# In-place projection in one two-half feature buffer, with three large product slots, graded first-tile chunks and unrolled SP, PE and ACT programs

A Trainium2 kernel in raw Bass, reviewed for correctness before it was run.

## The reference

~~~python
import numpy as np
import jax
import jax.numpy as jnp
def _softmax(x, axis=-1):
    return jax.nn.softmax(x, axis=axis)
def _gelu(x):
    return jax.nn.gelu(x, approximate=True)
def _silu(x):
    return jax.nn.silu(x)
def _sigmoid(x):
    return jax.nn.sigmoid(x)
def _layernorm(x, axis=-1, eps=1e-05):
    m = jnp.mean(x, axis=axis, keepdims=True)
    v = jnp.var(x, axis=axis, keepdims=True)
    return (x - m) / jnp.sqrt(v + eps)
def _scatter_add(tgt, idx, src, axis=0):
    return tgt.at[idx].add(src)
def _segment_sum(src, seg, n):
    return jax.ops.segment_sum(src, seg, n)
kernel_name = 'mk_rec_standalone_d1_rec_r8_252215'
def setup_inputs(seed: int=0):
    np.random.seed(seed)
    _w = jnp.asarray
    def _rec_inputs():
        import jax
        import jax.numpy as jnp
        _rk = jax.random.key(seed)
        r_x = -0.000123307 + 1.00004 * jax.random.normal(jax.random.fold_in(_rk, 1), (512, 40, 128), jnp.float32)
        return r_x
    r_x = _rec_inputs()
    def _L0_rec_setup():
        import jax, jax.numpy as jnp
        import numpy as np
        NUM_FEAT = 40
        EMBED_DIM = 128
        BATCH = 256
        _I, _J = np.triu_indices(NUM_FEAT, k=1)
        PAIR_I = jnp.asarray(_I, dtype=jnp.int32)
        PAIR_J = jnp.asarray(_J, dtype=jnp.int32)
        key = jax.random.key(seed)
        k1, k2 = jax.random.split(key)
        x = jax.random.normal(k1, (BATCH, NUM_FEAT, EMBED_DIM), dtype=jnp.float32)
        W = jax.random.normal(k2, (EMBED_DIM, EMBED_DIM), dtype=jnp.float32) * (1.0 / np.sqrt(EMBED_DIM))
        return {'x': x, 'W': W}
    _L0_rec_all = _L0_rec_setup()
    _L0_rec_in = {k: v for k, v in _L0_rec_all.items() if k in ('W',)}
    del _L0_rec_all
    return {'r_x': r_x, 'L0_rec_W': _L0_rec_in['W']}
def reference(r_x, L0_rec_W):
    import jax
    import jax.numpy as jnp
    def _L0_rec_ref(x, W):
        import jax, jax.numpy as jnp
        import numpy as np
        NUM_FEAT = 40
        EMBED_DIM = 128
        BATCH = 256
        _I, _J = np.triu_indices(NUM_FEAT, k=1)
        PAIR_I = jnp.asarray(_I, dtype=jnp.int32)
        PAIR_J = jnp.asarray(_J, dtype=jnp.int32)
        proj = jnp.einsum('bnd,ed->bne', x, W)
        out = proj[:, PAIR_I, :] * proj[:, PAIR_J, :]
        return out
    y = _L0_rec_ref(r_x, L0_rec_W)
    return y
_drawn_inputs = setup_inputs
def setup_inputs(seed=0):
    import zlib
    import numpy as np
    out = dict(_drawn_inputs(seed))
    spreads = {}
    factors = {}
    for name, (base, spread) in spreads.items():
        noise = np.random.default_rng([zlib.crc32(name.encode()), seed]).standard_normal(out[name].shape)
        drawn = base * np.exp(spread * noise) if base else spread * noise
        out[name] = jnp.asarray(drawn.astype(out[name].dtype))
    for name, factor in factors.items():
        out[name] = (out[name] * factor).astype(out[name].dtype)
    return out
~~~

## The kernel before

This version passed the check below.

~~~python
import numpy as np
import concourse.bass as bass
from concourse import mybir
from contextlib import ExitStack
P = 128
FEATURES = 40
DIM = 128
PAIRS = FEATURES * (FEATURES - 1) // 2
FIRST_PAIR = [i * (FEATURES - 1) - i * (i - 1) // 2 for i in range(FEATURES)]
LOAD_FEATURES = 4
LOADS = FEATURES // LOAD_FEATURES
GROUP = 2
BANK_FEATURES = 2048 // (4 * DIM)
GROUPS = FEATURES // GROUP
GROUPS_PER_LOAD = LOAD_FEATURES // GROUP
CHUNK = 39
CHUNKS = PAIRS // CHUNK
SLOTS = 5
ROUNDS = CHUNKS // SLOTS
assert LOADS * LOAD_FEATURES == FEATURES and GROUPS * GROUP == FEATURES
assert CHUNKS * CHUNK == PAIRS and ROUNDS * SLOTS == CHUNKS and GROUPS % 2 == 0
assert GROUP <= BANK_FEATURES and LOAD_FEATURES % GROUP == 0
def load_range(load):
    return FEATURES - (load + 1) * LOAD_FEATURES, FEATURES - load * LOAD_FEATURES
def group_range(group):
    return FEATURES - (group + 1) * GROUP, FEATURES - group * GROUP
def chunk_range(chunk):
    return PAIRS - (chunk + 1) * CHUNK, PAIRS - chunk * CHUNK
def chunk_rows(chunk):
    low, high = chunk_range(chunk)
    rows = []
    for i in reversed(range(FEATURES - 1)):
        a, b = max(low, FIRST_PAIR[i]), min(high, FIRST_PAIR[i + 1])
        if a < b:
            rows.append((i, i + 1 + a - FIRST_PAIR[i], b - a, a - low))
    return rows
def group_of(i):
    return (FEATURES - 1 - i) // GROUP
def groups_for(chunk):
    return group_of(chunk_rows(chunk)[-1][0]) + 1 if chunk >= 0 else 0
def pairwise_products(nc, x, w, out):
    fp32 = mybir.dt.float32
    ALU = mybir.AluOpType
    tiles = x.shape[0] // P
    assert x.shape[0] == tiles * P and tiles % 2 == 0 and tiles >= 4
    with ExitStack() as ctx:
        def sbuf(name, shape):
            return ctx.enter_context(nc.sbuf_tensor(name, shape, fp32))
        def psum(name, shape):
            return ctx.enter_context(nc.psum_tensor(name, shape, fp32))
        def sem(name):
            return ctx.enter_context(nc.semaphore(name))
        x_in = [sbuf(f"x_in{h}", [P, FEATURES, DIM]) for h in range(2)]
        proj = sbuf("proj", [P, 2, FEATURES, DIM])
        products = [sbuf(f"products{s}", [P, CHUNK, DIM]) for s in range(SLOTS)]
        x_turned = [sbuf(f"x_turned{k}", [DIM, GROUP, P]) for k in range(2)]
        w_in = sbuf("w_in", [DIM, DIM])
        w_turned = sbuf("w_turned", [DIM, DIM])
        identity = sbuf("identity", [P, P])
        turned_ps = [psum(f"turned_ps{k}", [DIM, BANK_FEATURES, P]) for k in range(2)]
        proj_ps = [psum(f"proj_ps{k}", [P, BANK_FEATURES, DIM]) for k in range(2)]
        w_ps = psum("w_ps", [DIM, DIM])
        w_loaded = sem("w_loaded")
        x_loaded = [[sem(f"x_loaded{half}_{k}") for k in range(LOADS)] for half in range(2)]
        identity_zeroed = sem("identity_zeroed")
        identity_made = sem("identity_made")
        w_in_ps = sem("w_in_ps")
        w_ready = sem("w_ready")
        group_turned = sem("group_turned")
        x_turned_ready = sem("x_turned_ready")
        group_projected = sem("group_projected")
        proj_ready = sem("proj_ready")
        chunk_ready = sem("chunk_ready")
        proj_free = sem("proj_free")
        stored = [sem(f"stored{s}") for s in range(SLOTS)]
        block = ctx.enter_context(nc.Block())
        @block.sync
        def _(sp):
            for half in range(2):
                for load in range(LOADS):
                    a, b = load_range(load)
                    sp.dma_start(x_in[half][:, a:b, :],
                                 x[half * P:(half + 1) * P, a:b, :]).then_inc(x_loaded[half][load], 16)
            with sp.Fori(0, tiles) as tile:
                for chunk in range(CHUNKS):
                    a, b = chunk_range(chunk)
                    sp.wait_ge(chunk_ready, tile * CHUNKS + (chunk + 1))
                    sp.nop(nofuse=True)
                    sp.dma_start(out[bass.ds(tile * P, P), a:b, :],
                                 products[chunk % SLOTS][:, :, :]).then_inc(stored[chunk % SLOTS], 16)
            for slot in range(SLOTS):
                sp.wait_ge(stored[slot], 16 * tiles * ROUNDS)
        @block.gpsimd
        def _(pool):
            pool.memset(identity[:, :], 0.0).then_inc(identity_zeroed, 1)
            pool.wait_ge(identity_zeroed, 1)
            pool.affine_select(out=identity[:, :], in_=identity[:, :], compare_op=ALU.not_equal, fill=1.0,
                               base=0, pattern=[[-1, P]], channel_multiplier=1).then_inc(identity_made, 1)
        @block.tensor
        def _(pe):
            pe.wait_ge(identity_made, 1)
            pe.wait_ge(w_loaded, 16)
            pe.transpose(w_ps[:, :], w_in[:, :], identity[:, :]).then_inc(w_in_ps, 1)
            pe.wait_ge(w_ready, 1)
            def turn(pair, half, group):
                if group % GROUPS_PER_LOAD == 0:
                    pe.wait_ge(x_loaded[half][group // GROUPS_PER_LOAD], 16 * pair + 16)
                a, b = group_range(group)
                for n in range(a, b):
                    last = pe.transpose(turned_ps[group % 2][:, n - a, :], x_in[half][:, n, :], identity[:, :])
                last.then_inc(group_turned, 1)
            def project(pair, half, group):
                before = pair * 2 * GROUPS + half * GROUPS
                pe.wait_ge(x_turned_ready, before + (group + 1))
                if group >= 2:
                    pe.wait_ge(proj_ready, before + (group - 1))
                for k in range(GROUP):
                    last = pe.matmul(proj_ps[group % 2][:, k, :], x_turned[group % 2][:, k, :], w_turned[:, :],
                                     start=True, stop=True)
                last.then_inc(group_projected, 1)
            with pe.Fori(0, tiles // 2) as pair:
                for half in range(2):
                    turn(pair, half, 0)
                    for group in range(1, GROUPS):
                        turn(pair, half, group)
                        project(pair, half, group - 1)
                    project(pair, half, GROUPS - 1)
                    pe.wait_ge(proj_ready, pair * 2 * GROUPS + (half + 1) * GROUPS)
        @block.scalar
        def _(act):
            act.dma_start(w_in[:, :], w).then_inc(w_loaded, 16)
            act.wait_ge(w_in_ps, 1)
            act.copy(w_turned[:, :], w_ps[:, :]).then_inc(w_ready, 1)
            def carry_turned(pair, half, group):
                act.wait_ge(group_turned, pair * 2 * GROUPS + (half * GROUPS + group + 1))
                act.copy(x_turned[group % 2][:, :, :], turned_ps[group % 2][:, 0:GROUP, :]).then_inc(x_turned_ready, 1)
            def load_ahead(pair, half, load):
                a, b = load_range(load)
                act.dma_start(x_in[half][:, a:b, :],
                              x[bass.ds(pair * 2 * P + (half + 2) * P, P), a:b, :]).then_inc(x_loaded[half][load], 16)
            def carry_projected(pair, half, group):
                a, b = group_range(group)
                act.wait_ge(group_projected, pair * 2 * GROUPS + (half * GROUPS + group + 1))
                act.copy(proj[:, half, a:b, :], proj_ps[group % 2][:, 0:GROUP, :]).then_inc(proj_ready, 1)
            def carry_tile(pair, half, loads):
                act.wait_ge(proj_free, pair * 2 + (half + 1))
                carry_turned(pair, half, 0)
                for group in range(1, GROUPS):
                    carry_turned(pair, half, group)
                    if loads and group % GROUPS_PER_LOAD == GROUPS_PER_LOAD - 1:
                        load_ahead(pair, half, group // GROUPS_PER_LOAD)
                    carry_projected(pair, half, group - 1)
                carry_projected(pair, half, GROUPS - 1)
            with act.Fori(0, tiles // 2 - 1) as pair:
                for half in range(2):
                    carry_tile(pair, half, loads=True)
            for half in range(2):
                carry_tile(tiles // 2 - 1, half, loads=False)
        @block.vector
        def _(dve):
            def multiply_chunk(tile, chunk):
                slot = chunk % SLOTS
                first_group = groups_for(chunk - 1)
                for i, j, count, place in chunk_rows(chunk):
                    group = group_of(i)
                    if group >= first_group:
                        first_group = group + 1
                        dve.wait_ge(proj_ready, tile * GROUPS + (group + 1))
                    last = dve.tensor_tensor(
                        products[slot][:, place:place + count, :],
                        proj[:, tile % 2, i:i + 1, :].broadcast_to([P, count, DIM]),
                        proj[:, tile % 2, j:j + count, :], ALU.mult)
                last.then_inc(chunk_ready, 1)
            def give_back(tile):
                dve.wait_ge(chunk_ready, tile * CHUNKS + CHUNKS)
                dve.sem_inc(proj_free, 1)
            dve.sem_inc(proj_free, 2)
            for chunk in range(CHUNKS):
                if chunk >= SLOTS:
                    dve.wait_ge(stored[chunk % SLOTS], 16 * (chunk // SLOTS))
                multiply_chunk(0, chunk)
            give_back(0)
            with dve.Fori(1, tiles) as tile:
                for chunk in range(CHUNKS):
                    dve.wait_ge(stored[chunk % SLOTS], 16 * ROUNDS * tile + 16 * (chunk // SLOTS))
                    multiply_chunk(tile, chunk)
                give_back(tile)
_INS = ["r_x", "L0_rec_W"]
def kernel(**inputs):
    import concourse.bacc as _bacc
    from concourse.bass_utils import run_bass_kernel_spmd as _run
    nc = _bacc.Bacc("TRN2", target_bir_lowering=False, num_devices=1)
    arrays, args = {}, []
    for name in _INS:
        a = np.ascontiguousarray(inputs[name])
        arrays[f"in_{name}_dram"] = a
        args.append(nc.dram_tensor(f"in_{name}_dram", a.shape, mybir.dt.from_np(a.dtype), kind="ExternalInput").ap())
    shape = (inputs["r_x"].shape[0], PAIRS, DIM)
    args.append(nc.dram_tensor("out_dram", shape, mybir.dt.float32, kind="ExternalOutput").ap())
    pairwise_products(nc, *args)
    r = _run(nc, [arrays], core_ids=[0])
    return r.results[0]["out_dram"]
~~~

## The change

The kernel projects each batch tile's 40 features by W and writes all 780 pairwise products. This version drops the separate input buffer: `feats` receives raw x, PE transposes it, and ACT writes the projection back over the same features. The freed space goes to three product slots of up to 87 pairs, so stores become larger. The first tile uses growing chunks so that stores start early, and SP reloads a half once that half's products are finished.

~~~diff
--- before.py
+++ after.py
@@ -6,63 +6,64 @@
 FEATURES = 40
 DIM = 128
 PAIRS = FEATURES * (FEATURES - 1) // 2
 FIRST_PAIR = [i * (FEATURES - 1) - i * (i - 1) // 2 for i in range(FEATURES)]
-LOAD_FEATURES = 4
-LOADS = FEATURES // LOAD_FEATURES
 GROUP = 2
 BANK_FEATURES = 2048 // (4 * DIM)
 GROUPS = FEATURES // GROUP
-GROUPS_PER_LOAD = LOAD_FEATURES // GROUP
-CHUNK = 39
-CHUNKS = PAIRS // CHUNK
-SLOTS = 5
-ROUNDS = CHUNKS // SLOTS
-assert LOADS * LOAD_FEATURES == FEATURES and GROUPS * GROUP == FEATURES
-assert CHUNKS * CHUNK == PAIRS and ROUNDS * SLOTS == CHUNKS and GROUPS % 2 == 0
-assert GROUP <= BANK_FEATURES and LOAD_FEATURES % GROUP == 0
-def load_range(load):
-    return FEATURES - (load + 1) * LOAD_FEATURES, FEATURES - load * LOAD_FEATURES
+FIRST_LOADS = [(36, 40), (28, 36), (0, 28)]
+SLOTS = 3
+FIRST_SIZES = [30, 34, 38, 41, 44, 47, 50, 53, 56, 59, 62, 64, 66, 67, 69]
+SIZES = [87] * 6 + [86] * 3
+SLOT_PAIRS = max(FIRST_SIZES + SIZES)
+FIRST_ROUNDS = len(FIRST_SIZES) // SLOTS
+ROUNDS = len(SIZES) // SLOTS
+assert sum(FIRST_SIZES) == PAIRS and sum(SIZES) == PAIRS
+assert FIRST_ROUNDS * SLOTS == len(FIRST_SIZES) and ROUNDS * SLOTS == len(SIZES)
+assert GROUPS * GROUP == FEATURES and GROUPS % 2 == 0 and GROUP <= BANK_FEATURES
 def group_range(group):
     return FEATURES - (group + 1) * GROUP, FEATURES - group * GROUP
-def chunk_range(chunk):
-    return PAIRS - (chunk + 1) * CHUNK, PAIRS - chunk * CHUNK
-def chunk_rows(chunk):
-    low, high = chunk_range(chunk)
+def group_of(i):
+    return (FEATURES - 1 - i) // GROUP
+def chunk_ranges(sizes):
+    ranges, high = [], PAIRS
+    for size in sizes:
+        ranges.append((high - size, high))
+        high -= size
+    return ranges
+def chunk_rows(low, high):
     rows = []
     for i in reversed(range(FEATURES - 1)):
         a, b = max(low, FIRST_PAIR[i]), min(high, FIRST_PAIR[i + 1])
         if a < b:
             rows.append((i, i + 1 + a - FIRST_PAIR[i], b - a, a - low))
     return rows
-def group_of(i):
-    return (FEATURES - 1 - i) // GROUP
-def groups_for(chunk):
-    return group_of(chunk_rows(chunk)[-1][0]) + 1 if chunk >= 0 else 0
 def pairwise_products(nc, x, w, out):
     fp32 = mybir.dt.float32
     ALU = mybir.AluOpType
     tiles = x.shape[0] // P
     assert x.shape[0] == tiles * P and tiles % 2 == 0 and tiles >= 4
+    first_chunks = chunk_ranges(FIRST_SIZES)
+    chunks = chunk_ranges(SIZES)
     with ExitStack() as ctx:
         def sbuf(name, shape):
             return ctx.enter_context(nc.sbuf_tensor(name, shape, fp32))
         def psum(name, shape):
             return ctx.enter_context(nc.psum_tensor(name, shape, fp32))
         def sem(name):
             return ctx.enter_context(nc.semaphore(name))
-        x_in = [sbuf(f"x_in{h}", [P, FEATURES, DIM]) for h in range(2)]
-        proj = sbuf("proj", [P, 2, FEATURES, DIM])
-        products = [sbuf(f"products{s}", [P, CHUNK, DIM]) for s in range(SLOTS)]
+        feats = sbuf("feats", [P, 2, FEATURES, DIM])
+        products = [sbuf(f"products{s}", [P, SLOT_PAIRS, DIM]) for s in range(SLOTS)]
         x_turned = [sbuf(f"x_turned{k}", [DIM, GROUP, P]) for k in range(2)]
         w_in = sbuf("w_in", [DIM, DIM])
         w_turned = sbuf("w_turned", [DIM, DIM])
         identity = sbuf("identity", [P, P])
         turned_ps = [psum(f"turned_ps{k}", [DIM, BANK_FEATURES, P]) for k in range(2)]
         proj_ps = [psum(f"proj_ps{k}", [P, BANK_FEATURES, DIM]) for k in range(2)]
         w_ps = psum("w_ps", [DIM, DIM])
         w_loaded = sem("w_loaded")
-        x_loaded = [[sem(f"x_loaded{half}_{k}") for k in range(LOADS)] for half in range(2)]
+        first_loaded = [sem(f"first_loaded{k}") for k in range(len(FIRST_LOADS))]
+        tile_loaded = [sem(f"tile_loaded{half}") for half in range(2)]
         identity_zeroed = sem("identity_zeroed")
         identity_made = sem("identity_made")
         w_in_ps = sem("w_in_ps")
         w_ready = sem("w_ready")
@@ -70,122 +71,114 @@
         x_turned_ready = sem("x_turned_ready")
         group_projected = sem("group_projected")
         proj_ready = sem("proj_ready")
         chunk_ready = sem("chunk_ready")
-        proj_free = sem("proj_free")
         stored = [sem(f"stored{s}") for s in range(SLOTS)]
         block = ctx.enter_context(nc.Block())
         @block.sync
         def _(sp):
-            for half in range(2):
-                for load in range(LOADS):
-                    a, b = load_range(load)
-                    sp.dma_start(x_in[half][:, a:b, :],
-                                 x[half * P:(half + 1) * P, a:b, :]).then_inc(x_loaded[half][load], 16)
-            with sp.Fori(0, tiles) as tile:
-                for chunk in range(CHUNKS):
-                    a, b = chunk_range(chunk)
-                    sp.wait_ge(chunk_ready, tile * CHUNKS + (chunk + 1))
-                    sp.nop(nofuse=True)
-                    sp.dma_start(out[bass.ds(tile * P, P), a:b, :],
-                                 products[chunk % SLOTS][:, :, :]).then_inc(stored[chunk % SLOTS], 16)
+            for k, (a, b) in enumerate(FIRST_LOADS):
+                sp.dma_start(feats[:, 0, a:b, :], x[0:P, a:b, :]).then_inc(first_loaded[k], 16)
+            sp.dma_start(feats[:, 1, :, :], x[P:2 * P, :, :]).then_inc(tile_loaded[1], 16)
+            done = 0
+            for tile in range(tiles):
+                for k, (a, b) in enumerate(first_chunks if tile == 0 else chunks):
+                    done += 1
+                    sp.wait_ge(chunk_ready, done)
+                    sp.dma_start(out[tile * P:(tile + 1) * P, a:b, :],
+                                 products[k % SLOTS][:, 0:b - a, :]).then_inc(stored[k % SLOTS], 16)
+                if tile + 2 < tiles:
+                    sp.dma_start(feats[:, tile % 2, :, :],
+                                 x[(tile + 2) * P:(tile + 3) * P, :, :]).then_inc(tile_loaded[tile % 2], 16)
             for slot in range(SLOTS):
-                sp.wait_ge(stored[slot], 16 * tiles * ROUNDS)
+                sp.wait_ge(stored[slot], 16 * (FIRST_ROUNDS + (tiles - 1) * ROUNDS))
         @block.gpsimd
         def _(pool):
             pool.memset(identity[:, :], 0.0).then_inc(identity_zeroed, 1)
             pool.wait_ge(identity_zeroed, 1)
             pool.affine_select(out=identity[:, :], in_=identity[:, :], compare_op=ALU.not_equal, fill=1.0,
                                base=0, pattern=[[-1, P]], channel_multiplier=1).then_inc(identity_made, 1)
         @block.tensor
         def _(pe):
-            pe.wait_ge(identity_made, 1)
-            pe.wait_ge(w_loaded, 16)
-            pe.transpose(w_ps[:, :], w_in[:, :], identity[:, :]).then_inc(w_in_ps, 1)
-            pe.wait_ge(w_ready, 1)
-            def turn(pair, half, group):
-                if group % GROUPS_PER_LOAD == 0:
-                    pe.wait_ge(x_loaded[half][group // GROUPS_PER_LOAD], 16 * pair + 16)
+            def turn(half, group):
                 a, b = group_range(group)
                 for n in range(a, b):
-                    last = pe.transpose(turned_ps[group % 2][:, n - a, :], x_in[half][:, n, :], identity[:, :])
+                    last = pe.transpose(turned_ps[group % 2][:, n - a, :], feats[:, half, n, :], identity[:, :])
                 last.then_inc(group_turned, 1)
-            def project(pair, half, group):
-                before = pair * 2 * GROUPS + half * GROUPS
+            def project(before, group):
                 pe.wait_ge(x_turned_ready, before + (group + 1))
                 if group >= 2:
                     pe.wait_ge(proj_ready, before + (group - 1))
                 for k in range(GROUP):
                     last = pe.matmul(proj_ps[group % 2][:, k, :], x_turned[group % 2][:, k, :], w_turned[:, :],
                                      start=True, stop=True)
                 last.then_inc(group_projected, 1)
-            with pe.Fori(0, tiles // 2) as pair:
-                for half in range(2):
-                    turn(pair, half, 0)
-                    for group in range(1, GROUPS):
-                        turn(pair, half, group)
-                        project(pair, half, group - 1)
-                    project(pair, half, GROUPS - 1)
-                    pe.wait_ge(proj_ready, pair * 2 * GROUPS + (half + 1) * GROUPS)
+            def last_banks_left(before):
+                pe.wait_ge(proj_ready, before + GROUPS)
+            pe.wait_ge(identity_made, 1)
+            pe.wait_ge(w_loaded, 16)
+            pe.transpose(w_ps[:, :], w_in[:, :], identity[:, :]).then_inc(w_in_ps, 1)
+            starts = {group_of(b - 1): k for k, (a, b) in enumerate(FIRST_LOADS)}
+            pe.wait_ge(first_loaded[0], 16)
+            turn(0, 0)
+            pe.wait_ge(w_ready, 1)
+            for group in range(1, GROUPS):
+                if group in starts:
+                    pe.wait_ge(first_loaded[starts[group]], 16)
+                turn(0, group)
+                project(0, group - 1)
+            project(0, GROUPS - 1)
+            last_banks_left(0)
+            for tile in range(1, tiles):
+                pe.wait_ge(tile_loaded[tile % 2], 16 * ((tile + 1) // 2) if tile % 2 else 16 * (tile // 2))
+                turn(tile % 2, 0)
+                for group in range(1, GROUPS):
+                    turn(tile % 2, group)
+                    project(tile * GROUPS, group - 1)
+                project(tile * GROUPS, GROUPS - 1)
+                last_banks_left(tile * GROUPS)
         @block.scalar
         def _(act):
             act.dma_start(w_in[:, :], w).then_inc(w_loaded, 16)
             act.wait_ge(w_in_ps, 1)
             act.copy(w_turned[:, :], w_ps[:, :]).then_inc(w_ready, 1)
-            def carry_turned(pair, half, group):
-                act.wait_ge(group_turned, pair * 2 * GROUPS + (half * GROUPS + group + 1))
+            def carry_turned(tile, group):
+                act.wait_ge(group_turned, tile * GROUPS + group + 1)
                 act.copy(x_turned[group % 2][:, :, :], turned_ps[group % 2][:, 0:GROUP, :]).then_inc(x_turned_ready, 1)
-            def load_ahead(pair, half, load):
-                a, b = load_range(load)
-                act.dma_start(x_in[half][:, a:b, :],
-                              x[bass.ds(pair * 2 * P + (half + 2) * P, P), a:b, :]).then_inc(x_loaded[half][load], 16)
-            def carry_projected(pair, half, group):
+            def carry_projected(tile, group):
                 a, b = group_range(group)
-                act.wait_ge(group_projected, pair * 2 * GROUPS + (half * GROUPS + group + 1))
-                act.copy(proj[:, half, a:b, :], proj_ps[group % 2][:, 0:GROUP, :]).then_inc(proj_ready, 1)
-            def carry_tile(pair, half, loads):
-                act.wait_ge(proj_free, pair * 2 + (half + 1))
-                carry_turned(pair, half, 0)
+                act.wait_ge(group_projected, tile * GROUPS + group + 1)
+                act.copy(feats[:, tile % 2, a:b, :], proj_ps[group % 2][:, 0:GROUP, :]).then_inc(proj_ready, 1)
+            for tile in range(tiles):
+                carry_turned(tile, 0)
                 for group in range(1, GROUPS):
-                    carry_turned(pair, half, group)
-                    if loads and group % GROUPS_PER_LOAD == GROUPS_PER_LOAD - 1:
-                        load_ahead(pair, half, group // GROUPS_PER_LOAD)
-                    carry_projected(pair, half, group - 1)
-                carry_projected(pair, half, GROUPS - 1)
-            with act.Fori(0, tiles // 2 - 1) as pair:
-                for half in range(2):
-                    carry_tile(pair, half, loads=True)
-            for half in range(2):
-                carry_tile(tiles // 2 - 1, half, loads=False)
+                    carry_turned(tile, group)
+                    carry_projected(tile, group - 1)
+                carry_projected(tile, GROUPS - 1)
         @block.vector
         def _(dve):
-            def multiply_chunk(tile, chunk):
-                slot = chunk % SLOTS
-                first_group = groups_for(chunk - 1)
-                for i, j, count, place in chunk_rows(chunk):
-                    group = group_of(i)
-                    if group >= first_group:
-                        first_group = group + 1
-                        dve.wait_ge(proj_ready, tile * GROUPS + (group + 1))
+            def multiply_chunk(tile, k, low, high, seen):
+                for i, j, count, place in chunk_rows(low, high):
+                    if group_of(i) >= seen:
+                        seen = group_of(i) + 1
+                        dve.wait_ge(proj_ready, tile * GROUPS + seen)
                     last = dve.tensor_tensor(
-                        products[slot][:, place:place + count, :],
-                        proj[:, tile % 2, i:i + 1, :].broadcast_to([P, count, DIM]),
-                        proj[:, tile % 2, j:j + count, :], ALU.mult)
+                        products[k % SLOTS][:, place:place + count, :],
+                        feats[:, tile % 2, i:i + 1, :].broadcast_to([P, count, DIM]),
+                        feats[:, tile % 2, j:j + count, :], ALU.mult)
                 last.then_inc(chunk_ready, 1)
-            def give_back(tile):
-                dve.wait_ge(chunk_ready, tile * CHUNKS + CHUNKS)
-                dve.sem_inc(proj_free, 1)
-            dve.sem_inc(proj_free, 2)
-            for chunk in range(CHUNKS):
-                if chunk >= SLOTS:
-                    dve.wait_ge(stored[chunk % SLOTS], 16 * (chunk // SLOTS))
-                multiply_chunk(0, chunk)
-            give_back(0)
+                return seen
+            seen = 0
+            for k, (low, high) in enumerate(first_chunks):
+                if k >= SLOTS:
+                    dve.wait_ge(stored[k % SLOTS], 16 * (k // SLOTS))
+                seen = multiply_chunk(0, k, low, high, seen)
             with dve.Fori(1, tiles) as tile:
-                for chunk in range(CHUNKS):
-                    dve.wait_ge(stored[chunk % SLOTS], 16 * ROUNDS * tile + 16 * (chunk // SLOTS))
-                    multiply_chunk(tile, chunk)
-                give_back(tile)
+                seen = 0
+                for k, (low, high) in enumerate(chunks):
+                    dve.wait_ge(stored[k % SLOTS],
+                                16 * ROUNDS * tile + 16 * (FIRST_ROUNDS - ROUNDS + k // SLOTS))
+                    seen = multiply_chunk(tile, k, low, high, seen)
 _INS = ["r_x", "L0_rec_W"]
 def kernel(**inputs):
     import concourse.bacc as _bacc
     from concourse.bass_utils import run_bass_kernel_spmd as _run
~~~

## The check

The check is the build for the chip, then a run in the instruction-level simulator with its race detector on. The run must end, and the outputs must be finite and agree with the reference within bounds. The ways it can end:

A. it passes
B. a data race: two accesses to the same memory (SBUF, PSUM or DRAM) that nothing orders, a PSUM bank conflict among them
C. a semaphore race: a wait that different increments can meet, or an increment or clear that is not ordered with a wait and can change what the wait sees
D. deadlock or hang: instructions wait on each other for ever, whether the build finds the cycle, the simulator stops, or the run times out
E. NaN or inf turns up in an output or on the way
F. wrong values: finite, but they differ from the reference by more than the check allows
G. a read of memory that was never written or still holds another tile's data, or an access out of bounds
H. the build refuses the kernel: no space, an operand or instruction that the hardware rules do not allow, or a check of the builder such as low-precision accumulation
I. the chip stops the program with an error

## The review, before the run

**`feats`, the buffer that now does three jobs.** For each half the writers are the load DMA and ACT, and the readers are PE and DVE.
- Load to transpose: PE waits on `first_loaded` or `tile_loaded`. `FIRST_LOADS` starts map to groups `group_of(39)=0`, `group_of(35)=2` and `group_of(27)=6`. Groups 0–1 cover features 36–39, groups 2–5 cover 28–35, and groups 6–19 the rest, so every transpose follows its load.
- Transpose to overwrite: `carry_projected` waits for `group_projected` at `tile * GROUPS + group + 1`. PE issues that group's `project` after its `turn`, and the matmul itself waits on `x_turned_ready`. Raw x has therefore been read before ACT replaces it. Other groups occupy disjoint features.
- Projection to product: DVE waits `proj_ready >= tile * GROUPS + seen` with `seen = group_of(i) + 1`. Every j exceeds i, so j's group is the same or earlier.
- Product to reload: SP issues the load for `tile + 2` after waiting for that tile's last chunk (`done` = 15, 24). The last chunk includes i = 0, so DVE has already waited for all 20 groups. DVE, ACT and PE accesses to the half are all ordered before the load.
- Removing `proj_free` is covered: ACT's write for tile t needs PE's transpose, which needs `tile_loaded`, which needs all products of tile t−2.

**`tile_loaded` counts.** Tile 1 waits 16, tile 2 waits 16 on the other semaphore, and tile 3 waits 32. The second load on `tile_loaded[1]` is issued only after tile 1's products, so it cannot satisfy tile 1's wait.

**Product slots.** Tile 0 has 15 chunks, five per slot. Later tiles have nine, three per slot. Before chunk k of tile t ≥ 1, a slot has had 5 + 3(t−1) + k//3 stores. The wait is `16 * ROUNDS * tile + 16 * (FIRST_ROUNDS - ROUNDS + k // SLOTS)`, or 16(3t + 2 + k//3), which is equal. For t = 1, k = 0 it is 80. The final wait is 16·(5 + 9) = 224, matching 42 stores over three slots. `chunk_ready` ends at 42 on both sides.

**Chunk shapes.** `FIRST_SIZES` and `SIZES` each sum to 780. `chunk_rows` covers each range without gaps, and the store reads only `0:b - a`, so no unwritten slot bytes are sent. Within a tile, chunks descend with i, so carrying `seen` across them is valid; it is reset in the loop body.

**PSUM.** `turn(g)` reuses a turned bank after `project(g-2)` waited for its copy. `project(g)` waits for `proj_ready` of g−2. `last_banks_left` covers groups 0 and 1 of the next tile. `turn(0, 0)` now precedes the wait on `w_ready`, but it writes `turned_ps0` while ACT reads `w_ps`. The four other PSUM tensors fill whole banks, so these banks differ.

**`x_turned`.** `carry_turned(g)` follows `carry_projected(g-2)`, which waited for the matmuls that read that buffer.

**Deadlock.** SP alternates stores and loads in the order DVE produces chunks. DVE needs only stores three chunks back. Tile t+1's load is already issued before tile t's chunks are awaited. No cycle was found.

**Space and operands.** The total is 40960 + 3·44544 + 2048 + 1536 = 178176 bytes per partition, less than the earlier 185344. The largest store row is 44544 bytes, below 64 KiB. The DVE operands and the dynamic `tile % 2` index have the same form as before.

**Numerics.** The transposes, fp32 matmuls and fp32 products are unchanged.

**Least trusted place.** This is the SP reload of `feats`. It has no wait of its own and relies on the preceding store's `sp.wait_ge(chunk_ready, done)`, now without the `nop(nofuse=True)`. The wait may be fused into the store, but the Trainium skill's DMA page says semaphore waits happen on the issuing sequencer before dispatch, so the later load still follows it. The earlier `load_ahead` likewise relied on a wait placed before a preceding instruction, and it passed.

Chances: A 91%, B 4%, C 1%, D 1%, E 0.3%, F 0.7%, G 0.5%, H 1.2%, I 0.3%.

Forecast: A.

## The result

The version passed the check. It also gave the right result on a Trainium2 chip.

## Why

This version is shown passing the check and giving the right result on the chip, and no other run of it is shown. No run leaves a part out, so each broken variant below is reasoned and was not run.

**Raw x replaced in place.** ACT writes the projection over the features that PE transposed. The order is a chain. PE runs `turn` for a group before `project` for it, the matmul waits on `x_turned_ready`, and ACT waits with `act.wait_ge(group_projected, tile * GROUPS + group + 1)`. The transposes are therefore finished before the overwrite. Each group owns its own two features, so overwriting one group touches neither raw x of later groups nor projections that DVE is reading. If ACT wrote the whole half after the first group, some later transposes would no longer read raw x (not run).

**Reload of a half.** SP loads tile t+2 into half `tile % 2` after all of tile t's store waits. For tile 0 the last wait is `chunk_ready >= 15`, and for tile 1 it is 24. The increment sits on the last product of each chunk, and DVE issues its products in order. The final chunk uses feature 0, whose group is 19. By then `dve.wait_ge(proj_ready, tile * GROUPS + seen)` has been passed with `seen` at 20, so ACT's 20 copies and PE's reads of that half lie earlier in the chain. Moving the load ahead of the store loop would let it overwrite features that DVE still needs (not run).

**The dropped `proj_free`.** In the earlier version x arrived in its own buffer, possibly before the old products were finished, so ACT needed a separate permit. Here raw x and the projection share the bytes. ACT cannot write a group of tile t before PE has transposed that group, and from tile 2 on PE waits on `tile_loaded` for a load that comes after tile t−2's products. The reload gives the permit.

**Product slots with two chunk plans.** Tile 0 uses each slot five times and later tiles use it three times. Before chunk k of tile t ≥ 1, a slot has had 5 + 3(t−1) + k//3 stores. The wait is 16·(3t + 2 + k//3), the same number: 80 at t = 1, k = 0. Without the term `FIRST_ROUNDS - ROUNDS` that wait would be 48, and DVE could write a slot whose store was still reading it (not run).

Equal totals do not settle it alone. The DMA page of the Trainium skill, "DMA: Bandwidth & Descriptors", warns that two DMAs in flight on one semaphore can fill a count early. Here the next store on a slot needs `chunk_ready` for a chunk that DVE writes only after the previous store's wait, so each `stored` semaphore has at most one store in flight.

**Two load semaphores.** Tile 1 waits for 16 on `tile_loaded[1]` and tile 3 for 32. Tile 2 waits for 16 on `tile_loaded[0]`. Tile 3's load is issued after tile 1's products, so it cannot help to meet tile 1's wait. A single semaphore for both halves could mix increments from two loads in flight (not run).

**PSUM and space.** PE turns into one bank while ACT empties the other, and `project` waits for `proj_ready` of the group two back. The SBUF total is 178176 bytes per partition, below the earlier 185344.

**What is not settled.** ACT's own order may already imply what `last_banks_left` waits for, and no run shows whether it is needed. Why the earlier SP loop had `sp.nop(nofuse=True)` is not shown either; this run shows only that the version without it passes.

## On a chip

The check's race detector counts a PSUM bank conflict as a race, and the version passed it, but the simulator is not the chip's real engine and DMA timing. The Trainium skill's page "PSUM — Partial Sum Buffer" says that a bank collision on the chip raises an error and can corrupt data. Here the chip result was right, which shows no harm in that run; the code's waits, more than one good run, are the ground for expecting the same again.

## The review in hindsight

The forecast was right. The step that decided it was following one half of `feats` through load, transpose, overwrite, product and reload. It closed with "Removing `proj_free` is covered", because ACT's write needs PE's transpose, which needs the reload, which needs the old products. It also put its least trust in the SP reload, the place where the new scheme depends on a wait attached to other work.

There is one real gap. For the product slots the review compared counts, found them equal, and did not say why a later store cannot add to the same semaphore early. Equal counts are not enough when a later DMA could add to the same semaphore early. The code closes this: SP issues a slot's next store only after `sp.wait_ge(chunk_ready, done)`, and DVE raises that count only after waiting for the slot's previous store. The review worked out the matching argument for `tile_loaded` but not for `stored`.

## What to carry to other kernels

When two buffers are merged into one and a release semaphore disappears, follow one region through every role and find the wait that now does the old release's work. When a first trip uses a different number of chunks from later trips, recompute each wait from the real number of earlier increments, at the first trip after the change of plan. For each wait on a DMA semaphore that counts only the earlier DMAs, also check that no later DMA can increment it before the earlier ones have landed.
